# A change to a kernel

A Trainium2 kernel in raw Bass. Each change is traced through the code before it is run; then its result is given, and at the end why.

## The inputs

From the reference program:

~~~python
kernel_name = 'mk_adj_resnorm_d4_adj_r2_ce3f48'
~~~

The reference program's inputs, by name, type and shape:

~~~text
x: float32 [5120, 64]
adj: float32 [5120, 5120]
L0_gnn_W_u: float32 [64, 64]
L0_gnn_diag_u: float32 [2048]
L0_gnn_par_u: float32 [2]
L0_gnn_W_i: float32 [64, 64]
L0_gnn_diag_i: float32 [3072]
L0_gnn_par_i: float32 [2]
L0_gnn_ln_gamma: float32 [64]
L0_gnn_ln_beta: float32 [64]
L2_gnn_W: float32 [128, 64]
L2_gnn_b: float32 [64]
L3_gnn_weight: float32 [4, 64, 64]
L3_gnn_bias: float32 [64]
~~~

## The kernel

This version passes the check below. Lines that stand in the diff are not repeated here, as marked.

~~~python
from contextlib import ExitStack
import concourse.bass as bass
from concourse import mybir
F32 = mybir.dt.float32
F32R = mybir.dt.float32r
ALU = mybir.AluOpType
ACT = mybir.ActivationFunctionType
AX = mybir.AxisListType
P = 128
LN_EPS = 1e-5
L2_EPS = 1e-12
def build(nc, x, adj, w_u, diag_u, par_u, w_i, diag_i, par_i, gamma, beta, l2_w, l2_b, l3_w, l3_b, out):
    N, F = x.shape
    BLK = 512
    NB = N // BLK
    TB = BLK // P
# ... lines 17 to 25 stand in the diff
    assert NB % NAT == 0 and NB % 2 == 0
    at_dram = nc.dram_tensor("a_transposed", [NB, NB, P, TB * BLK], F32, kind="Internal").ap()
    a_blocks = adj.rearrange("(t p) j -> p t j", p=P)
    x_rows = x.rearrange("(t p) f -> p t f", p=P)
    out_rows = out.rearrange("(t p) f -> p t f", p=P)
    ctx = ExitStack()
    with ctx:
        def sb(name, shape, dt=F32):
            return ctx.enter_context(nc.sbuf_tensor(name, shape, dt))
        def pb(name):
            return ctx.enter_context(nc.psum_tensor(name, [P, BLK], F32))
        def sem(name):
            return ctx.enter_context(nc.semaphore(name))
        at_raw = sb("at_raw", [P, NB, TB, BLK])
        at_hi = sb("at_hi", [P, 2 * 2, HT, BLK], F32R)
# ... lines 41 to 48 stand in the diff
        y_turned = sb("y_turned", [P, BLK])
        x_turned = sb("x_turned", [F, BLK])
        ta, tb_ = (sb(f"temp{k}", [P, TB, F]) for k in range(2))
        stats = sb("stats", [P, TB, nc.vector.BN_STATS_DIM])
        mean_var = sb("mean_var", [P, TB, nc.vector.BN_AGGR_DIM])
        row_sum = sb("row_sum", [P, TB])
        power_in = sb("power_in", [P, TB])
        power_out = sb("power_out", [P, TB])
        ident = sb("ident", [P, P])
        ident2 = sb("ident2", [P, F])
        w0 = sb("w0", [F, 2, F])
        w2x = sb("w2x", [F, 2, F])
        w3x = sb("w3x", [F, 2, F])
        twice = sb("twice", [P, 4, F])
        diag_flat = sb("diag_flat", [NT, P])
        diag = sb("diag", [P, NT])
        par = sb("par", [P, 2, 2])
        par_prod = sb("par_prod", [P, 2])
        vec = sb("vec", [P, 4, F])
# ... lines 68 to 84 stand in the diff
        x_loaded = sem("x_loaded")
        x_reloaded = sem("x_reloaded")
        ident_ready = sem("ident_ready")
        diag_turned = sem("diag_turned")
        xt_ready = sem("xt_ready")
        xt_copied = sem("xt_copied")
        xw_ready = sem("xw_ready")
        xw_used = sem("xw_used")
        nat_loaded = [sem(f"nat_loaded{k}") for k in range(NAT)]
        nat_summed = sem("nat_summed")
        u_added = sem("u_added")
        u_copied = sem("u_copied")
        u_back = sem("u_back")
        u_ready = sem("u_ready")
        turned = sem("turned")
        at_evacuated = sem("at_evacuated")
        at_stored = [sem(f"at_stored{k}") for k in range(NB)]
        hi_ready = sem("hi_ready")
        lo_ready = sem("lo_ready")
        multiplied = sem("multiplied")
# ... lines 105 to 112 stand in the diff
        pow_ready = sem("pow_ready")
        rows_ready = sem("rows_ready")
        out_ready = sem("out_ready")
        stored = sem("stored")
        block = ctx.enter_context(nc.Block())
        N_CONSTS = 22
        N_ROOTS = 6 * NB
        X_TIMES = (1, 2)
        def at(s, r):
            return r if s % 2 == 0 else NB - 1 - r
        blocks = []
        after = {}
        def then(*what):
            after.setdefault(len(blocks) - 1, []).append(what)
        for s in range(SWEEPS):
            ends, begins = s > 0, s < SWEEPS - 1
            if ends and s > 0:
                then("turn", s, 0)
            head = HEAD[s]
            if ends and begins:
                for r in range(1, head + 1):
                    blocks += [(s, r, q, True, False) for q in range(r)]
                    then("turn", s, r)
                for r in range(head + 1):
                    blocks += [(s, r, q, False, True) for q in range(r + 1)]
                    then("keep", s, r)
                for r in range(head + 1, NB):
                    blocks += [(s, r, q, True, True) for q in range(r - 1)]
                    if r - 1 > head:
                        blocks += [(s, r - 1, r - 1, False, True)]
                        then("keep", s, r - 1)
                    blocks += [(s, r, r - 1, True, True)]
                    then("turn", s, r)
                blocks += [(s, NB - 1, NB - 1, False, True)]
                then("keep", s, NB - 1)
            else:
# ... lines 149 to 160 stand in the diff
            def load(j, i):
                n = NB * j + i
                if not (isinstance(j, int) and j == 0 and i < NAT):
                    sp.wait_ge(u_added, n - NAT + 1)
                    sp.wait_ge(nat_summed, n - NAT + 1)
                sp.dma_start(nat[:, i % NAT], a_blocks[:, i * TB:(i + 1) * TB, bass.ds(j * BLK, BLK)])\
                    .then_inc(nat_loaded[i % NAT], 16)
            for i in range(NB):
                load(0, i)
            with sp.Fori(1, NB) as j:
                for i in range(NB):
# ... lines 172 to 181 stand in the diff
                sp.wait_ge(out_ready, r + 1)
                i = at(SWEEPS - 1, r)
                sp.dma_start(out_rows[:, i * TB:(i + 1) * TB, :], rows[:, i * TB:(i + 1) * TB, :])\
                    .then_inc(stored, 16)
            sp.wait_ge(stored, 16 * NB)
        @block.gpsimd
        def _(pool):
            nc.gpsimd.memset(ident[:, :], 0.0).then_inc(ident_ready, 1)
            pool.wait_ge(ident_ready, 1)
            nc.gpsimd.affine_select(out=ident[:, :], in_=ident[:, :], compare_op=ALU.not_equal, fill=1.0,
                                    base=0, pattern=[[-1, P]], channel_multiplier=1).then_inc(ident_ready, 1)
            with pool.Fori(0, N_ROOTS) as n:
                pool.wait_ge(var_ready, n + 1)
                nc.gpsimd.tensor_tensor(power_out[:, :], power_in[:, :], minus_half[:, :], ALU.pow)\
                    .then_inc(pow_ready, 1)
        @block.scalar
        def _(act):
            def const(dst, src):
                act.dma_start(dst, src).then_inc(consts_loaded, 16)
            const(diag_flat[0:UT, :], diag_u.rearrange("(t p) -> t p", p=P))
            const(diag_flat[UT:NT, :], diag_i.rearrange("(t p) -> t p", p=P))
            const(par[:, 0, :], par_u.partition_broadcast(P))
            const(par[:, 1, :], par_i.partition_broadcast(P))
            const(w0[:, 0, :], w_u)
            const(w0[:, 1, :], w_i)
            for k, v in enumerate((gamma, beta, l2_b, l3_b)):
                const(vec[:, k, :], v.partition_broadcast(P))
            const(w2x[:, 0, :], l2_w[0:F, :])
            const(w2x[:, 1, :], l2_w[F:2 * F, :])
            const(w3x[:, 0, :], l3_w[0])
            const(w3x[:, 1, :], l3_w[2])
            for h in range(2):
                half = slice(h * F, (h + 1) * F)
                const(twice[half, 0, :], l2_w[F:2 * F, :])
                for k in range(1, 4):
                    const(twice[half, k, :], l3_w[k])
            def split_hi(m, raw, slot):
                for h in range(2):
                    act.wait_ge(multiplied, 2 * m + h + 1)
                    nc.scalar.activation(at_hi[:, 2 * slot + h], at_raw[:, raw, h * HT:(h + 1) * HT],
                                         ACT.Copy).then_inc(hi_ready, 1)
            def store(j, i):
                act.wait_ge(at_evacuated, TB * (NB * j + i + 1))
                act.dma_start(at_dram[i, bass.ds(j, 1)].rearrange("o p n -> p (o n)"),
                              at_raw[:, i].rearrange("p t n -> p (t n)")).then_inc(at_stored[i], 16)
            def column(j, first):
                for i in range(NB):
                    if not first:
                        act.wait_ge(at_evacuated, TB * (NB * (j - 1) + i + 1))
                        split_hi(NB * (j - 1) + i, i, i % 2)
                    if i > 0:
                        store(j, i - 1)
                    if not first:
                        act.wait_ge(lo_ready, 2 * (NB * (j - 1) + i + 1))
                        act.wait_ge(at_stored[i], 16 * j)
                    for t in range(TB):
                        act.wait_ge(turned, TB * (NB * j + i) + t + 1)
                        nc.scalar.activation(at_raw[:, i, t, :], ps_t[t][:, :], ACT.Copy)\
                            .then_inc(at_evacuated, 1)
                store(j, NB - 1)
# ... lines 242 to 272 stand in the diff
            pe.wait_ge(ident_ready, 2)
            pe.wait_ge(consts_loaded, 16 * N_CONSTS)
            pe.matmul(ps_back[:, 0:NT], diag_flat[:, :], ident[0:NT, 0:NT], start=True, stop=True)\
                .then_inc(diag_turned, 1)
            pe.wait_ge(x_loaded, 16)
            def turn_x_in(i):
                if i > 0:
                    pe.wait_ge(xt_copied, i)
                for t in range(TB):
                    mm = pe.transpose(ps_xt_in[0:F, t * P:(t + 1) * P], rows[:, i * TB + t, :], ident[:, :])
                mm.then_inc(xt_ready, 1)
            def times_w(i):
                pe.wait_ge(xt_copied, i + 1)
                if i > 0:
                    pe.wait_ge(xw_used, i)
                for t in range(TB):
                    mm = pe.matmul(xw_in[:, t, :], x_turned[:, t * P:(t + 1) * P], w0[:, int(i >= UB), :],
                                   start=True, stop=True)
                mm.then_inc(xw_ready, 1)
            def multiply(m, slot, products):
                for t in range(TB):
                    if t % HT == 0:
                        pe.wait_ge(lo_ready, 2 * m + t // HT + 1)
                    for left, acc, start, stop in products:
                        for half in (at_hi, at_lo):
                            mm = pe.matmul(acc[:, :], left[:, t].rearrange("p h f -> p (h f)"),
                                           half[:, 2 * slot + t // HT, t % HT, :],
                                           start=start and t == 0 and half is at_hi,
                                           stop=stop and t == TB - 1 and half is at_lo)
                    if t % HT == HT - 1:
                        mm.then_inc(multiplied, 1)
            def h_part(j, i):
                m = NB * j + i
                pe.wait_ge(h_free, m + 1)
                multiply(m, i % 2, [(u_split, ps_h[i % 2], True, True)])
            def u_turn_back(j):
                pe.wait_ge(u_copied, j + 1)
                for t in range(TB):
                    mm = pe.matmul(back[:, t, :], y_turned[:, t * P:(t + 1) * P], ident2[:, :],
                                   start=True, stop=True)
                mm.then_inc(u_back, 1)
            def column(j, first):
                for i in range(NB):
                    n = NB * j + i
                    if first and i + 1 < NB:
                        turn_x_in(i + 1)
                    pe.wait_ge(nat_loaded[i % NAT], 32 * j + 16 * (i // NAT + 1))
                    for t in range(TB):
                        if not (first and i == 0):
                            pe.wait_ge(at_evacuated, TB * (n - 1) + t + 1)
                        for c in range(TB):
                            mm = pe.transpose(ps_t[t][:, c * P:(c + 1) * P],
                                              nat[:, i % NAT, c, t * P:(t + 1) * P], ident[:, :])
                        mm.then_inc(turned, 1)
                    if first:
                        if i + 1 < NB:
                            times_w(i + 1)
                        pe.wait_ge(xw_used, i + 1)
                    elif i == 0:
                        pe.wait_ge(u_copied, j)
                    for c in range(TB):
                        side = slice(c % 2 * F, (c % 2 + 1) * F)
                        mm = pe.matmul(ps_u[side, :], rows[:, i * TB + c, :], nat[:, i % NAT, c, :],
                                       start=i == 0 and c < 2, stop=i == NB - 1 and c >= TB - 2)
                    mm.then_inc(u_added, 1)
                    if not first:
                        if i == 0:
                            u_turn_back(j - 1)
                            pe.wait_ge(u_ready, j)
                        else:
                            h_part(j - 1, i - 1)
                if not first:
                    h_part(j - 1, NB - 1)
            turn_x_in(0)
            times_w(0)
            column(0, True)
            with pe.Fori(1, NB) as j:
# ... lines 350 to 364 stand in the diff
                    ((yw[0], ident2[:, :], None), (yw[1], y_w(1), w3x[:, 0, :]), (yw[2], y_w(3), w3x[:, 1, :])),
                    ((yw[0], ident2[:, :], None), (yw[1], y_w(2), None)),
                    ((yw[0], y_w(3), None),))
            def turn_x(s, r):
                i = at(s, r)
# ... lines 370 to 418 stand in the diff
            def split_rows(src, dst_hi, dst_lo):
                V.tensor_copy(dst_hi, src)
                dve.drain()
                return V.tensor_tensor(dst_lo, src, dst_hi.bitcast(F32), ALU.subtract)
            V.memset(minus_half[:, :], -0.5)
            V.memset(part[:, 0:N // 2], 0.0).then_inc(h_free, 1)
            V.memset(part[:, N // 2:N], 0.0).then_inc(h_free, 1)
            dve.wait_ge(consts_loaded, 16 * N_CONSTS)
            dve.wait_ge(ident_ready, 2)
            V.tensor_tensor(ident2[:, :], ident[:, 0:F], ident[:, F:P], ALU.add)
            V.tensor_tensor(par_prod[:, :], par[:, :, 0], par[:, :, 1], ALU.mult)
            dve.drain()
            dve.wait_ge(diag_turned, 1)
            V.tensor_scalar(diag[:, 0:UT], ps_back[:, 0:UT], par_prod[:, 0:1], None, ALU.mult)
            V.tensor_scalar(diag[:, UT:NT], ps_back[:, UT:NT], par_prod[:, 1:2], None, ALU.mult)
            dve.drain()
            def make_e(i):
                tiles = slice(i * TB, (i + 1) * TB)
                dve.wait_ge(xt_ready, i + 1)
                V.tensor_copy(x_turned[:, :], ps_xt_in[0:F, :]).then_inc(xt_copied, 1)
                dve.wait_ge(xw_ready, i + 1)
                V.tensor_tensor(ta[:, :, :], xw_in,
                                diag[:, tiles].unsqueeze(2).broadcast_to([P, TB, F]), ALU.mult)
                dve.drain()
                V.tensor_tensor(rows[:, tiles, :], rows[:, tiles, :], ta[:, :, :], ALU.add).then_inc(xw_used, 1)
                dve.drain()
            def split_lo_half(m, raw, slot, h):
                dve.wait_ge(hi_ready, 2 * m + h + 1)
                V.tensor_tensor(at_lo[:, 2 * slot + h], at_raw[:, raw, h * HT:(h + 1) * HT],
                                at_hi[:, 2 * slot + h].bitcast(F32), ALU.subtract).then_inc(lo_ready, 1)
            def split_lo(m, raw):
                for h in range(2):
                    split_lo_half(m, raw, raw % 2, h)
            def add_h(j, i):
                m = NB * j + i
                dve.wait_ge(multiplied, 2 * m + 6)
                cols = slice(i * BLK, (i + 1) * BLK)
                V.tensor_tensor(part[:, cols], part[:, cols], ps_h[i % 2][:, :], ALU.add).then_inc(h_free, 1)
            def copy_u(j):
                dve.wait_ge(u_added, NB * j + NB)
                V.tensor_copy(y_turned[:, :], ps_u[:, :]).then_inc(u_copied, 1)
            def split_u(j):
                dve.wait_ge(u_back, j + 1)
                split_rows(back, u_split[:, :, 0, :], u_split[:, :, 1, :]).then_inc(u_ready, 1)
            def column(j, first):
                for i in range(NB):
                    if first and i + 1 < NB:
                        make_e(i + 1)
                    if not first:
                        if i == 0:
                            copy_u(j - 1)
                        split_lo(NB * (j - 1) + i, i)
                        if i == 0:
                            split_u(j - 1)
                        else:
                            add_h(j - 1, i - 1)
                    dve.wait_ge(nat_loaded[i % NAT], 32 * j + 16 * (i // NAT + 1))
                    V.reduce_sum(row_part[:, i * TB:(i + 1) * TB, bass.ds(j, 1)].rearrange("p t o -> p (t o)"),
                                 nat[:, i % NAT], AX.X).then_inc(nat_summed, 1)
                if not first:
                    add_h(j - 1, NB - 1)
            make_e(0)
            column(0, True)
            with dve.Fori(1, NB) as j:
                column(j, False)
            copy_u(NB - 1)
            split_lo(BLOCKS - NB, 0)
            split_u(NB - 1)
            dve.drain()
            V.reduce_sum(inv_deg[:, :], row_part[:, :, :], AX.X)
            dve.drain()
            V.tensor_scalar(inv_deg[:, :], inv_deg[:, :], 1.0, 1.0, ALU.add, ALU.max)
            dve.drain()
            V.reciprocal(inv_deg[:, :], inv_deg[:, :])
            roots = [0]
            def ask_power():
                dve.drain().then_inc(var_ready, 1)
                roots[0] += 1
                return roots[0]
            def over_rows(v):
                return v.unsqueeze(2).broadcast_to([P, TB, F])
            def vec_rows(k):
                return vec[:, k, :].unsqueeze(1).broadcast_to([P, TB, F])
            def rows_of(t, i):
                return t[:, i * TB:(i + 1) * TB]
            def norm(src, dst):
                for t in range(TB):
                    V.bn_stats(stats[:, t, :], src[:, t, :])
                dve.drain()
                for t in range(TB):
                    V.bn_aggr(mean_var[:, t, :], stats[:, t, :])
# ... lines 510 to 528 stand in the diff
                V.tensor_tensor(ta[:, :, :], tb_[:, :, :], vec_rows(1), ALU.add)
                dve.drain()
# ... lines 531 to 540 stand in the diff
                dve.drain().then_inc(y_used, 1)
                V.reduce_sum(row_sum[:, :], ta[:, :, :], AX.X)
# ... lines 543 to 588 stand in the diff
                dve.drain()
# ... lines 590 to 600 stand in the diff
                dve.wait_ge(y_back, n + 1)
# ... lines 602 to 609 stand in the diff
            for i in range(NB):
                dve.wait_ge(multiplied, 2 * (BLOCKS - NB + i) + 6)
                if i > 0:
                    dve.wait_ge(y_back, i)
                V.tensor_tensor(y_turned[:, :], part[:, i * BLK:(i + 1) * BLK], ps_h[i % 2][:, :], ALU.add)
                dve.drain().then_inc(hy_ready, 1)
# ... lines 616 to 646 stand in the diff
    import numpy as np
    import concourse.bacc as bacc
    from concourse.bass_utils import run_bass_kernel_spmd
    nc = bacc.Bacc("TRN2", target_bir_lowering=False, num_devices=1)
    arrays, args = {}, []
    for name in _INS:
        a = np.ascontiguousarray(inputs[name])
        arrays[f"in_{name}"] = a
        args.append(nc.dram_tensor(f"in_{name}", a.shape, mybir.dt.from_np(a.dtype), kind="ExternalInput").ap())
    out = nc.dram_tensor("out_0", arrays["in_x"].shape, F32, kind="ExternalOutput").ap()
    build(nc, *args, out)
    r = run_bass_kernel_spmd(nc, [arrays], core_ids=[0])
    return r.results[0]["out_0"]
~~~

## The check

Each version is built for the chip and then run in the instruction-level simulator with its race detector on. The run must end, and the outputs must be finite and agree with the reference within bounds. A version can fail by a data race, a semaphore race, a deadlock, NaN or inf, wrong values, a read of memory that it has not written, or a refusal by the build. The simulator fills memory that was never written with NaN and refuses most reads of bytes that still belong to an earlier tile. The race detector takes semaphore waits and drains, with what follows from them, as order. Queue order serves between TensorE's matmuls and transposes, except in the row-tile case below; on another engine it does not order a compute instruction's write after an earlier compute instruction's read, whatever the distance. It also counts as data races, when nothing orders them, two engines on one PSUM bank and 32-partition quadrant, reads included; two matmuls from different row tiles of one tiling mode into one bank and quadrant; and two Pool instructions in which different Q7 cores both read or both write the same 16 partitions, the cores being counted from each operand's start partition. A wait on an engine's compute instruction covers its earlier compute instructions. Most reads of SBUF or PSUM bytes last written under another tensor's name are refused, padding included.

## Change 1, to the kernel above

~~~diff
--- before.py
+++ after.py
@@ -17,9 +17,9 @@
     NT = N // P
     UB = diag_u.shape[0] // BLK
     UT = UB * TB
-    RING = 8
+    RING = NB
     SWEEPS = 6
-    HEAD = (0, 3, 3, 2, 2, 0)
+    HEAD = (0, 2, 2, 1, 1, 0)
     HT = TB // 2
     NAT = 5
     BLOCKS = NB * NB
@@ -41,8 +41,6 @@
         at_lo = sb("at_lo", [P, 2 * 2, HT, BLK], F32R)
         rows = sb("rows", [P, NT, F])
         part = sb("part", [P, N])
-        l3_sum = at_raw[:, RING:NB].rearrange("p s t n -> p (s t n)")[:, 0:NT * F]\
-            .rearrange("p (t f) -> p t f", t=NT)
         row_part = sb("row_part", [P, NT, NB])
         inv_deg = sb("inv_deg", [P, NT])
         u_split = sb("u_split", [P, TB, 2, F], F32R)
@@ -68,17 +66,19 @@
         minus_half = sb("minus_half", [P, TB])
         with nc.sbuf_tensor("nat", [P, NAT, TB, BLK], F32) as nat:
             pass
-        xs = [sb(f"xs{k}", [P, NT, 2, F], F32R) for k in range(2)]
+        vectors = sb("vectors", [P, NT, 2, F])
+        l3_sum = sb("l3_sum", [P, NT, F])
         ps_t = [pb(f"ps_turn{k}") for k in range(TB)]
         ps_u = pb("ps_u")
         ps_h = [pb(f"ps_h{k}") for k in range(2)]
         ps_back = pb("ps_back")
         back = ps_back[:, 0:TB * F].rearrange("p (t f) -> p t f", t=TB)
-        ps_y = ps_u
-        ps_z = ps_h
-        yw = [ps_t[k][:, 0:TB * F].rearrange("p (t f) -> p t f", t=TB) for k in range(3)]
+        ps_both = [ps_u, ps_back]
+        ps_single = [ps_h, [ps_u, ps_t[2]]]
+        yw = [ps_t[k // 2][:, k % 2 * TB * F:(k % 2 + 1) * TB * F].rearrange("p (t f) -> p t f", t=TB)
+              for k in range(4)]
         ps_xt = ps_t[3]
-        xa = back
+        xa = yw[3]
         ps_xt_in = ps_h[0]
         xw_in = ps_h[1][:, 0:TB * F].rearrange("p (t f) -> p t f", t=TB)
         consts_loaded = sem("consts_loaded")
@@ -105,8 +105,10 @@
         h_free = sem("h_free")
         hy_ready = sem("hy_ready")
         raw_loaded = [sem(f"raw_loaded{k}") for k in range(RING)]
-        z_copied = sem("z_copied")
-        y_copied = sem("y_copied")
+        block_done = sem("block_done")
+        single_copied = sem("single_copied")
+        kept = sem("kept")
+        y_added = sem("y_added")
         y_back = sem("y_back")
         y_used = sem("y_used")
         var_ready = sem("var_ready")
@@ -149,12 +151,27 @@
                 for r in range(0 if begins else 1, NB):
                     blocks += [(s, r, q, ends, begins) for q in range(r + begins)]
                     then("keep" if begins else "turn", s, r)
-        def opens(b, what):
-            return blocks[b][what] and not any(c[:2] == blocks[b][:2] and c[what] for c in blocks[:b])
-        def closes(b, what):
-            return blocks[b][what] and not any(c[:2] == blocks[b][:2] and c[what] for c in blocks[b + 1:])
-        def done(b):
-            return 4 + 2 * (BLOCKS + b + 1)
+        turns = {}
+        for b, events in sorted(after.items()):
+            for what, s, r in events:
+                if what == "turn":
+                    turns.setdefault(b + (4 <= r < NB - 1), []).append((s, r))
+        def sums(b):
+            s, r, q, ends, begins = blocks[b]
+            if ends and begins:
+                return [("y", s, r), ("z", s, r)]
+            if begins and (s == 0 or q == r):
+                return [("single", s, r)]
+            return [("y" if ends else "z", s, r)]
+        sums_of = [sums(b) for b in range(len(blocks))]
+        def opens(b):
+            return not any(sums_of[b][0] in c for c in sums_of[:b])
+        def closes(b):
+            return not any(sums_of[b][0] in c for c in sums_of[b + 1:])
+        def half(k):
+            return slice(k % 2 * F, (k % 2 + 1) * F)
+        def y_parts(s):
+            return half(s - 1) if s < SWEEPS - 1 else slice(0, P)
         @block.sync
         def _(sp):
             sp.dma_start(rows[:, :, :], x_rows).then_inc(x_loaded, 16)
@@ -172,10 +189,14 @@
                     load(j, i)
             sp.wait_ge(u_added, BLOCKS)
             sp.dma_start(rows[:, :, :], x_rows).then_inc(x_reloaded, 16)
-            for s in at_stored:
-                sp.wait_ge(s, 16 * NB)
             for b, (s, r, q, _, _) in enumerate(blocks):
-                sp.wait_ge(lo_ready, 2 * (BLOCKS + b - RING + 1 if b >= RING else BLOCKS - NB + b + 1))
+                if s == 0 and q == 0:
+                    sp.wait_ge(at_stored[r], 16 * NB)
+                if b >= RING:
+                    sp.wait_ge(block_done, b - RING + 1)
+                else:
+                    sp.wait_ge(lo_ready, 2 * (BLOCKS - NB + b + 1))
+                    sp.wait_ge(at_stored[b], 16 * NB)
                 sp.dma_start(at_raw[:, b % RING].rearrange("p t n -> p (t n)"), at_dram[at(s, r), at(s, q)])\
                     .then_inc(raw_loaded[b % RING], 16)
             for r in range(NB):
@@ -242,31 +263,30 @@
             column(0, True)
             with act.Fori(1, NB) as j:
                 column(j, False)
+            def keep_single(b, s, r):
+                act.wait_ge(block_done, b + 1)
+                act.wait_ge(y_back, NB * s + r + 1)
+                i = at(s, r)
+                nc.scalar.activation(part[:, i * BLK:(i + 1) * BLK], ps_single[s == 0][r % 2][:, :],
+                                     ACT.Copy).then_inc(single_copied, 1)
+            keeps_0 = [(b, s, r) for b in range(len(blocks)) for what, s, r in after.get(b, ())
+                       if what == "keep" and s == 0]
             for i in range(NB):
                 act.wait_ge(at_evacuated, TB * (BLOCKS - NB + i + 1))
                 split_hi(BLOCKS - NB + i, i, i % 2)
-            def copies(b):
+                if i >= 3:
+                    keep_single(*keeps_0[i - 3])
+            for keep in keeps_0[NB - 3:]:
+                keep_single(*keep)
+            for b in range(len(blocks)):
                 for what, s, r in after.get(b, ()):
-                    if what == "keep":
-                        act.wait_ge(multiplied, done(b))
-                        act.wait_ge(y_back, NB * s + r + 1)
-                        i = at(s, r)
-                        nc.scalar.activation(part[:, i * BLK:(i + 1) * BLK], ps_z[(NB * s + r) % 2][:, :], ACT.Copy)\
-                            .then_inc(z_copied, 1)
-                        continue
-                    act.wait_ge(y_back, NB * s + r)
+                    if what == "keep" and s > 0:
+                        keep_single(b, s, r)
+                for s, r in turns.get(b, ()):
                     if s - 1 in X_TIMES:
+                        act.wait_ge(y_back, NB * s + r)
                         act.wait_ge(xt_ready, NB * (s - X_TIMES[0]) + r + 1)
                         nc.scalar.activation(x_turned[:, :], ps_xt[0:F, :], ACT.Copy).then_inc(xt_copied, 1)
-                    if r > 0:
-                        act.wait_ge(multiplied, done(b))
-                        nc.scalar.activation(y_turned[:, :], ps_y[:, :], ACT.Copy).then_inc(y_copied, 1)
-            for b in range(len(blocks)):
-                act.wait_ge(raw_loaded[b % RING], 16 * (b // RING + 1))
-                split_hi(BLOCKS + b, b % RING, b % 2)
-                if b > 0:
-                    copies(b - 1)
-            copies(len(blocks) - 1)
         @block.tensor
         def _(pe):
             pe.sem_inc(multiplied, 4)
@@ -350,15 +370,6 @@
                 column(j, False)
             u_turn_back(NB - 1)
             pe.wait_ge(u_ready, NB)
-            for i in range(NB):
-                h_part(NB - 1, i)
-                pe.wait_ge(hy_ready, i + 1)
-                if i > 0:
-                    pe.wait_ge(y_used, i)
-                for t in range(TB):
-                    mm = pe.matmul(back[:, t, :], y_turned[:, t * P:(t + 1) * P], ident2[:, :],
-                                   start=True, stop=True)
-                mm.then_inc(y_back, 1)
             y_w = lambda k: twice[:, k, :]
             TURN = (((yw[0], ident2[:, :], None),),
                     ((yw[0], y_w(0), w2x[:, 1, :]), (xa, None, w2x[:, 0, :])),
@@ -370,49 +381,82 @@
                 pe.wait_ge(rows_ready, NB * s - r)
                 pe.wait_ge(y_used, NB * s + r)
                 for t in range(TB):
-                    mm = pe.transpose(ps_xt[0:F, t * P:(t + 1) * P], rows[:, i * TB + t, :], ident[:, :])
+                    mm = pe.transpose(ps_xt[0:F, t * P:(t + 1) * P], vectors[:, i * TB + t, (s - 1) % 2, :],
+                                      ident[:, :])
                 mm.then_inc(xt_ready, 1)
             def turn(s, r):
                 i = at(s, r)
-                pe.wait_ge(z_copied, NB * s - r)
+                if r > 0:
+                    pe.wait_ge(y_added, (NB - 1) * (s - 1) + r)
+                else:
+                    pe.wait_ge(single_copied, NB * s)
+                    if s > 1:
+                        pe.wait_ge(kept, (NB - 1) * (s - 1))
                 if s - 1 in X_TIMES:
                     pe.wait_ge(xt_copied, NB * (s - X_TIMES[0]) + r + 1)
-                if r > 0:
-                    pe.wait_ge(y_copied, (NB - 1) * (s - 1) + r)
                 pe.wait_ge(y_used, NB * s + r)
                 for dst, w_product, w_x in TURN[s - 1]:
                     for t in range(TB):
-                        cols = slice(t * P, (t + 1) * P)
                         terms = []
                         if w_product is not None:
                             terms.append((part[:, i * BLK + t * P:i * BLK + (t + 1) * P], w_product))
-                            if r > 0:
-                                terms.append((y_turned[:, cols], w_product))
                         if w_x is not None:
-                            terms.append((x_turned[:, cols], w_x))
+                            terms.append((x_turned[:, t * P:(t + 1) * P], w_x))
                         for n, (left, right) in enumerate(terms):
                             mm = pe.matmul(dst[:, t, :], left, right, start=n == 0, stop=n == len(terms) - 1)
                 mm.then_inc(y_back, 1)
-            for b, (s, r, q, ends, begins) in enumerate(blocks):
-                for what, s_, r_ in after.get(b, ()):
-                    if what == "turn" and s_ - 1 in X_TIMES:
-                        turn_x(s_, r_)
-                products = []
-                j = at(s, q) * TB
+            def multiply_block(b):
+                s, r, q, ends, begins = blocks[b]
+                pe.wait_ge(raw_loaded[b % RING], 16 * (b // RING + 1))
                 if ends:
                     pe.wait_ge(rows_ready, NB * s - q)
-                    if opens(b, 3) and (NB - 1) * (s - 1) + r > 1:
-                        pe.wait_ge(y_copied, (NB - 1) * (s - 1) + r - 1)
-                    products.append((xs[(s - 1) % 2][:, j:j + TB], ps_y, opens(b, 3), closes(b, 3)))
                 if begins:
                     pe.wait_ge(rows_ready, NB * s + q + 1)
-                    if opens(b, 4) and NB * s + r > 1:
-                        pe.wait_ge(z_copied, NB * s + r - 1)
-                    products.append((xs[s % 2][:, j:j + TB], ps_z[(NB * s + r) % 2], opens(b, 4), closes(b, 4)))
-                multiply(BLOCKS + b, b % 2, products)
-                for what, s_, r_ in after.get(b, ()):
-                    if what == "turn":
-                        turn(s_, r_)
+                start, stop = opens(b), closes(b)
+                if start and sums_of[b][0][0] == "single":
+                    if NB * s + r > 1:
+                        pe.wait_ge(single_copied, NB * s + r - 1)
+                elif start:
+                    two_before = (NB - 1) * (s - 1) + r - 2
+                    if two_before > 0:
+                        pe.wait_ge(y_added, two_before)
+                        pe.wait_ge(kept, min(two_before, (NB - 1) * (SWEEPS - 2)))
+                which = s - 1 if ends else s
+                for t in range(TB):
+                    tile = at(s, q) * TB + t
+                    left = vectors[:, tile, which % 2, :]
+                    first, last = start and t == 0, stop and t == TB - 1
+                    if ends and begins:
+                        left = vectors[:, tile].rearrange("p h f -> p (h f)")
+                        acc = ps_both[r % 2][:, :]
+                    elif sums_of[b][0][0] == "single" or s == SWEEPS - 1:
+                        bank = ps_both[r % 2] if ends else ps_single[s == 0][r % 2]
+                        acc = bank[half(t), :]
+                        first, last = start and t < 2, stop and t >= TB - 2
+                    else:
+                        acc = ps_both[r % 2][half(which), :]
+                    mm = pe.matmul(acc, left, at_raw[:, b % RING, t, :], start=first, stop=last)
+                mm.then_inc(block_done, 1)
+            row_0 = [[b for b in range(len(blocks)) if blocks[b][:2] == (0, r)] for r in range(NB)]
+            for i in range(NB):
+                h_part(NB - 1, i)
+                for b in row_0[i - 2] if i >= 2 else ():
+                    multiply_block(b)
+                pe.wait_ge(hy_ready, i + 1)
+                if i > 0:
+                    pe.wait_ge(y_used, i)
+                for t in range(TB):
+                    mm = pe.matmul(back[:, t, :], y_turned[:, t * P:(t + 1) * P], ident2[:, :],
+                                   start=True, stop=True)
+                mm.then_inc(y_back, 1)
+            for b in range(len(blocks)):
+                for s, r in turns.get(b, ()):
+                    if s - 1 in X_TIMES:
+                        turn_x(s, r)
+                if not (blocks[b][0] == 0 and blocks[b][1] < NB - 2):
+                    multiply_block(b)
+                for s, r in turns.get(b, ()):
+                    turn(s, r)
         @block.vector
         def _(dve):
             V = nc.vector
@@ -510,19 +554,17 @@
                 dve.drain()
                 V.tensor_scalar(power_in[:, :], mean_var[:, :, 1], LN_EPS, None, ALU.add)
                 n = ask_power()
-                yield
                 dve.wait_ge(pow_ready, n)
                 for t in range(TB):
                     V.tensor_scalar(dst[:, t, :], src[:, t, :], mean_var[:, t, 0:1], power_out[:, t:t + 1],
                                     ALU.subtract, ALU.mult)
                 dve.drain()
-            def split_vectors(src, k, i):
-                hi, lo = rows_of(xs[k % 2], i)[:, :, 0, :], rows_of(xs[k % 2], i)[:, :, 1, :]
-                split_rows(src, hi, lo).then_inc(rows_ready, 1)
+            def vectors_of(k, i):
+                return rows_of(vectors, i)[:, :, k % 2, :]
             def end_l0(i):
                 x_i = rows_of(rows, i)
                 dve.wait_ge(y_back, i + 1)
-                yield from norm(back, ta)
+                norm(back, ta)
                 dve.drain().then_inc(y_used, 1)
                 V.tensor_tensor(tb_[:, :, :], ta[:, :, :], vec_rows(0), ALU.mult)
                 dve.drain()
@@ -531,10 +573,10 @@
                 V.scalar_tensor_tensor(out=tb_[:, :, :], in0=x_i, scalar=2.0, in1=ta[:, :, :],
                                        op0=ALU.mult, op1=ALU.add)
                 dve.drain()
-                yield from norm(tb_, x_i)
-                split_vectors(x_i, 0, i)
+                norm(tb_, vectors_of(0, i))
+                dve.drain().then_inc(rows_ready, 1)
             def end_l1(i, n):
-                x_i = rows_of(rows, i)
+                x_i = vectors_of(0, i)
                 dve.wait_ge(y_back, n + 1)
                 V.tensor_tensor(ta[:, :, :], yw[0], x_i, ALU.mult)
                 V.tensor_scalar(tb_[:, :, :], x_i, 0.9, 1.0, ALU.mult, ALU.add)
@@ -543,46 +585,40 @@
                 dve.drain()
                 V.tensor_scalar(row_sum[:, :], row_sum[:, :], 0.01, None, ALU.mult)
                 dve.drain()
-                yield
                 V.tensor_tensor(ta[:, :, :], tb_[:, :, :], over_rows(row_sum[:, :]), ALU.subtract)
                 dve.drain()
-                yield from norm(ta, x_i)
-                split_vectors(x_i, 1, i)
+                norm(ta, vectors_of(1, i))
+                dve.drain().then_inc(rows_ready, 1)
             def end_l2(i, n):
-                x_i = rows_of(rows, i)
+                x_i = vectors_of(1, i)
                 dve.wait_ge(y_back, n + 1)
                 V.tensor_tensor(ta[:, :, :], yw[0], over_rows(rows_of(inv_deg, i)), ALU.mult)
                 dve.drain()
                 V.tensor_tensor(tb_[:, :, :], xa, ta[:, :, :], ALU.add)
                 dve.drain().then_inc(y_used, 1)
-                yield
                 V.tensor_tensor(ta[:, :, :], tb_[:, :, :], vec_rows(2), ALU.add)
                 dve.drain()
                 V.tensor_scalar(tb_[:, :, :], ta[:, :, :], 0.0, None, ALU.max)
                 dve.drain()
-                yield
                 V.tensor_tensor(ta[:, :, :], tb_[:, :, :], tb_[:, :, :], ALU.mult)
                 dve.drain()
                 V.reduce_sum(row_sum[:, :], ta[:, :, :], AX.X)
                 dve.drain()
                 V.tensor_scalar(power_in[:, :], row_sum[:, :], L2_EPS * L2_EPS, None, ALU.max)
                 root = ask_power()
-                yield
                 dve.wait_ge(pow_ready, root)
                 V.tensor_tensor(ta[:, :, :], tb_[:, :, :], over_rows(power_out[:, :]), ALU.mult)
                 dve.drain()
                 V.tensor_tensor(tb_[:, :, :], ta[:, :, :], x_i, ALU.add)
                 dve.drain()
-                yield
-                yield from norm(tb_, x_i)
-                split_vectors(x_i, 2, i)
+                norm(tb_, vectors_of(2, i))
+                dve.drain().then_inc(rows_ready, 1)
             def end_t1(i, n):
                 dve.wait_ge(y_back, n + 1)
-                split_vectors(yw[0], 3, i)
+                V.tensor_copy(vectors_of(3, i), yw[0]).then_inc(rows_ready, 1)
                 total = rows_of(l3_sum, i)
-                V.tensor_tensor(total, yw[1], rows_of(rows, i), ALU.add)
-                dve.drain()
-                yield
+                V.tensor_tensor(total, yw[1], vectors_of(2, i), ALU.add)
+                dve.drain()
                 V.tensor_tensor(total, total, yw[2], ALU.subtract)
                 dve.drain().then_inc(y_used, 1)
                 V.tensor_tensor(total, total, vec_rows(3), ALU.add)
@@ -590,11 +626,8 @@
             def end_t2(i, n):
                 total = rows_of(l3_sum, i)
                 dve.wait_ge(y_back, n + 1)
-                V.scalar_tensor_tensor(out=ta[:, :, :], in0=yw[0], scalar=2.0, in1=rows_of(rows, i),
-                                       op0=ALU.mult, op1=ALU.subtract)
-                dve.drain()
-                split_vectors(ta[:, :, :], 4, i)
-                yield
+                V.scalar_tensor_tensor(out=vectors_of(4, i), in0=yw[0], scalar=2.0, in1=vectors_of(2, i),
+                                       op0=ALU.mult, op1=ALU.subtract).then_inc(rows_ready, 1)
                 V.scalar_tensor_tensor(out=total, in0=yw[1], scalar=2.0, in1=total, op0=ALU.mult, op1=ALU.add)
                 dve.drain().then_inc(y_used, 1)
             def end_l3(i, n):
@@ -602,8 +635,7 @@
                 V.scalar_tensor_tensor(out=ta[:, :, :], in0=yw[0], scalar=2.0, in1=rows_of(l3_sum, i),
                                        op0=ALU.mult, op1=ALU.add)
                 dve.drain().then_inc(y_used, 1)
-                yield
-                yield from norm(ta, rows_of(rows, i))
+                norm(ta, rows_of(rows, i))
                 dve.drain().then_inc(out_ready, 1)
             ENDS = (end_l1, end_l2, end_t1, end_t2, end_l3)
             dve.wait_ge(x_reloaded, 16)
@@ -616,31 +648,25 @@
                 dve.drain().then_inc(h_free, 1)
                 if i + 1 < NB:
                     split_lo(BLOCKS - NB + i + 1, i + 1)
-                for _ in end_l0(i):
-                    pass
-            def last_before(t, s, r):
-                needs = [b for b in range(t + 1, len(blocks)) if blocks[b][0] == s and blocks[b][2] == r
-                         and blocks[b][4]]
-                turns = [b for b in range(t + 1, len(blocks)) if any(a[0] == "turn" for a in after.get(b, ()))]
-                return min(needs[:1] + turns[:1] + [len(blocks)]) - 1
-            waiting, OVER = [], object()
+                end_l0(i)
             for b in range(len(blocks)):
-                while any(b > last + 2 for last, _ in waiting):
-                    for _ in waiting.pop(0)[1]:
-                        pass
-                for h in range(2):
-                    split_lo_half(BLOCKS + b, b % RING, b % 2, h)
-                    if waiting and next(waiting[0][1], OVER) is OVER:
-                        waiting.pop(0)
-                for what, s, r in after.get(b - 1, ()):
+                for what, s, r in after.get(b, ()):
+                    if r == 0 or (what == "keep" and s == 0):
+                        continue
+                    i = at(s, r)
+                    parts = y_parts(s) if what == "turn" else half(s)
+                    cols = slice(i * BLK, (i + 1) * BLK)
+                    dve.wait_ge(block_done, b + 1)
                     if what == "turn":
-                        waiting.append((last_before(b - 1, s, r), ENDS[s - 1](at(s, r), NB * s + r)))
-            for what, s, r in after.get(len(blocks) - 1, ()):
-                if what == "turn":
-                    waiting.append((0, ENDS[s - 1](at(s, r), NB * s + r)))
-            for _, end in waiting:
-                for _ in end:
-                    pass
+                        dve.wait_ge(single_copied, NB * s - r)
+                        if (NB - 1) * (s - 1) - r > 0:
+                            dve.wait_ge(kept, (NB - 1) * (s - 1) - r)
+                    else:
+                        dve.wait_ge(single_copied, NB * s + r + 1)
+                    V.tensor_tensor(part[parts, cols], part[parts, cols], ps_both[r % 2][parts, :], ALU.add)\
+                        .then_inc(y_added if what == "turn" else kept, 1)
+                for s, r in turns.get(b, ()):
+                    ENDS[s - 1](at(s, r), NB * s + r)
 _INS = ["x", "adj", "L0_gnn_W_u", "L0_gnn_diag_u", "L0_gnn_par_u", "L0_gnn_W_i", "L0_gnn_diag_i", "L0_gnn_par_i",
         "L0_gnn_ln_gamma", "L0_gnn_ln_beta", "L2_gnn_W", "L2_gnn_b", "L3_gnn_weight", "L3_gnn_bias"]
 def kernel(**inputs):
~~~

### Trace

1. The hunks in order.
 - Constants: `RING = NB`, smaller `HEAD`.
 - `l3_sum` leaves `at_raw`; `xs` (F32R) gives way to `vectors` and `l3_sum` where `nat` lay.
 - PSUM: `ps_both`, `ps_single`, four `yw` on `ps_t[0]` and `ps_t[1]`; `xa` moves.
 - Semaphores: `block_done`, `single_copied`, `kept` and `y_added` replace `z_copied` and `y_copied`.
 - Host lists: `turns`, `sums`, `opens`, `closes`, `half`, `y_parts`.
 - SP: new waits before the reload of `at_raw`.
 - ACT: `keep_single` is interleaved with the last `split_hi` calls; the sweep splits go.
 - PE: fp32 `multiply_block`; row 0-sweep blocks enter the `h_part` loop.
 - DVE: generators become plain calls; the waiting list becomes direct adds into `part`.

2. Sizes. `assert NB % NAT == 0 and NB % 2 == 0` with `NAT = 5` makes NB a multiple of 10. `at_raw` takes 8 KiB per block, so 20 blocks would take 160 KiB, and with `at_hi`, `at_lo` and `nat` exceed the usable SBUF. So NB = 10, BLOCKS = 100, NT = 40, and F = 64. The old `xs` took 2 × 20 KiB. The new `vectors` takes 40·2·64·4 = 20480 bytes and `l3_sum` 10240, together 30 KiB inside the 40 KiB that `nat` had. Space closes.

3. Who writes `vectors` before the first read, and is `nat` finished? `norm(tb_, vectors_of(0, i))` writes them on DVE after `dve.wait_ge(x_reloaded, 16)`. SP starts that load after `sp.wait_ge(u_added, BLOCKS)`, and DVE's own `nat` sums are covered by its drains. `multiply_block` waits for `rows_ready` of NB·s + q + 1. `l3_sum` is first written in `end_t1`. These close.

4. PSUM sharing. Could row 1 of sweep s overwrite row 9 of sweep s − 1, both in `ps_both[1]`? The wait in `multiply_block` asks only for 9(s−1) − 1, which covers row 8. PE first runs `turn(s, 0)`, however, which waits for `kept` at 9(s−1), and the previous sweep's `turn` for r = 9 waited for its `y_added`. Row 1 of s = 1 follows `y_used` ≥ 10, so `end_l0` has read `back`. `ps_single[1]` uses `ps_u` (freed by `u_copied`) and `ps_t[2]`, whose last ACT copy precedes `split_hi` for 90 on ACT and so is covered by `lo_ready`.
 Operands: each DVE op takes one PSUM input, and the matmuls write 64-partition halves, as `ps_u[side, :]` did. These close.

5. `part` counts. For a turn add at (s, r), the column was kept at row 9 − r of sweep s − 1. It needs `single_copied` ≥ 10(s−1) + 10 − r, which is `NB * s - r`, and `kept` ≥ 9(s−1) − r; both are waited. `keep_single` waits for `y_back` at NB·s + r + 1, so the PE read of that column is over. Consistent.

6. Can the new interleave in the last column make progress? PE's loop is, for each i: `h_part(NB - 1, i)`, then `for b in row_0[i - 2] if i >= 2 else ()` with `multiply_block(b)`, then `pe.wait_ge(hy_ready, i + 1)`, then the matmuls into `back` with `.then_inc(y_back, 1)`. Sweep 0 gives row r the blocks q = 0..r, so row 0 is b = 0, row 1 is b = 1–2, row 2 is b = 3–5, and row 3 is b = 6–9.
 SP loads block b < 10 after `sp.wait_ge(lo_ready, 2 * (BLOCKS - NB + b + 1))`. Hence b = 0 needs 182 (m = 90 split), b = 5 needs 192 (m = 95), b = 6 needs 194 (m = 96), b = 7 needs 196 (m = 97), and b = 9 needs 200.

7. The early trips. DVE calls `split_lo(BLOCKS - NB, 0)` before the loop, then in trip i: wait for `multiplied` of m = 90 + i, add, `hy_ready`, `split_lo(BLOCKS - NB + i + 1, i + 1)`, `end_l0(i)`. `end_l0(i)` opens with `dve.wait_ge(y_back, i + 1)`.
 - i = 2: PE needs b = 0 and `lo_ready` 182, long met.
 - i = 3: b = 1, 2 need up to 186, that is m = 92, split in DVE trip 1. Met.
 - i = 4: b = 3–5 need up to 192, that is m = 95, split in DVE trip 4. That trip needs `multiplied` for m = 94, posted by the `h_part` just before, and `y_back` 4, already posted. ACT reaches `split_hi(95)` after keeping row 1, whose blocks ran in PE trip 3. Its highest wait on `multiplied`, 192, is 4 + 2·94, posted with m = 93. Met.
 So b = 5 arrives with no slack to spare.

8. Trip i = 5. PE completes `h_part(9, 5)`, m = 95, and enters row 3: b = 6, 7, 8, 9. DVE trip 5 sees `multiplied` for m = 95, posts `hy_ready` 6, and splits m = 96. ACT can supply `hi_ready` for 96 because m = 94 is multiplied. `lo_ready` becomes 194, SP loads b = 6, and PE multiplies it.
 For b = 7 SP waits for `lo_ready` 196. The two increments belong to `split_lo(97, 7)`, in DVE trip 6. DVE is still in trip 5, in `end_l0(5)`, at `dve.wait_ge(y_back, 6)`. Only PE's `back` matmuls of i = 5 raise `y_back` to 6, and they stand after the row 3 loop. PE meanwhile sits at `pe.wait_ge(raw_loaded[b % RING], 16 * (b // RING + 1))` with b = 7, that is `raw_loaded[7]` ≥ 16.

9. Does another line break that circle? `lo_ready` is raised only in `split_lo_half`, and the sweep-time calls to it are removed. `raw_loaded[7]` is raised only by SP's load of b = 7. `y_back` stands at 5, from i = 0..4; its other source, `turn`, comes later in PE's program. `end_l0` no longer yields, and its wait on `y_back` precedes all else. The circle is PE → SP → DVE → PE, made of real waits, and no timing avoids it.

10. Weighing. The PSUM, SBUF and count checks close, and no build fault shows in the printed lines. The wait circle at i = 5 is certain on every schedule and is met before any sweep after sweep 0. The forecast is a hang, with PE at `raw_loaded[7]`, SP at `lo_ready` 196 and DVE at `y_back` 6.

Verdict before the run: it deadlocks (chance of passing: 4 in 100).

### Result

The version deadlocked.

~~~text
DeadlockException: Deadlock detected!
simulate(): machine quiescent with 10 timeline(s) still parked — deadlock:
  Core 0: PE waits for SP, SP waits for DVE, DVE waits for PE.
  The program has branches, so an instruction said to be still to come may never run.
  Core 0: PE is stuck at I-2821 (EventSemaphore, just before kernel.py:438): raw_loaded7 (Sem143) is 0 and must be >= 16. SP I-199 (DMACopy, kernel.py:200) would add 16, but comes 1 instruction after I-198, where SP is stuck; 32 more instructions would add to it.
  Core 0: SP is stuck at I-198 (EventSemaphore, just before kernel.py:200): lo_ready (Sem132) is 194 and must be >= 196. DVE I-6567 (TensorTensor, kernel.py:491) would add 1, but comes 46 instructions after I-6517, where DVE is stuck; 5 more instructions would add to it.
  Core 0: DVE is stuck at I-6517 (BNStats, kernel.py:550): y_back (Sem150) is 5 and must be >= 6. PE I-2843 (Matmult, kernel.py:449) would add 1, but comes 19 instructions after I-2821, where PE is stuck; 54 more instructions would add to it.
  Core 0: PL is stuck at I-884 (TensorTensor, kernel.py:216): var_ready (Sem152) is 10 and must be >= 11. DVE I-6528 (Drain, just before kernel.py:559) w
~~~

## Trying a fix

Steps 8 and 9 found this: PE awaits raw_loaded7, SP awaits lo_ready 196 at 194, DVE awaits y_back 6 at 5. The repair must let b = 7 reuse a slot already multiplied. `RING = NB` forbids that; seven slots are the most that trip 5 has freed.

~~~diff
--- before.py
+++ after.py
@@ -18,5 +18,5 @@
     UB = diag_u.shape[0] // BLK
     UT = UB * TB
-    RING = NB
+    RING = 7
     SWEEPS = 6
     HEAD = (0, 2, 2, 1, 1, 0)
~~~

Block 6 needs lo_ready 194, which the message shows reached. Blocks 7 to 9 reuse slots 0 to 2 after block_done 1 to 3, posted by PE trips 2 and 3. Later rows only need block_done. The at_stored waits for rows and slots 0 to 6 remain, raw_loaded counts follow RING, and space is unchanged. The risk is a hidden race or wrong value in the rewritten sweeps, which never ran; their counts appear consistent. Chance of passing: 82 in 100.

The patched version passed the check.

The pass confirms that seven slots open the circle. The patched version was not run on a chip. It cures the fault and gives up part of the change: slots 7 to 9 stay idle through all sweeps, so fewer blocks can be loaded ahead. "Later rows only need block_done" is false: `sp.wait_ge(at_stored[r], 16 * NB)` also holds each sweep-0 row's first load. The try's "which never ran" is also too wide: blocks 0 to 6 of sweep 0 ran before the hang. Its "must let b = 7 reuse a slot" is too strict: the rows from row 3 on could instead stay behind the `h_part` loop, with ACT's `keep_single` calls moved to match. That was not run. Moving DVE's `y_back` wait alone would not do: ACT reaches `split_hi` for m = 97 only after `keep_single` of row 3, which waits for `block_done` 10, and so for b = 7 to 9.

## Why change 1 failed

The rule comes from the code's own waits: a reload inside the `h_part` loop may need only slots whose split does not depend on anything that PE posts after its wait for that reload. Before the change that loop held no sweep blocks, so it needed no reload. A chip would hang too: the Trainium skill's page "Debugging Trainium Hangs" lists unsatisfiable waits as a cause.

The trace in hindsight. Steps 6 to 9 decided it, and the message confirms the trip and the block. Step 9 is false in "`raw_loaded[7]` is raised only by SP's load of b = 7": with `raw_loaded[b % RING]` and RING = 10, blocks 17, 27 and so on raise it as well, and the message counts 32 more. They stand later in the same stuck SP program, so the circle holds. The same step's "its other source, `turn`" leaves out the `back` matmuls of i = 6 to 9; with 50 turns they make the message's 54.

Step 4 is too wide in "the matmuls write 64-partition halves": for a block that both ends and begins, `acc = ps_both[r % 2][:, :]` covers all 128 partitions. This does not touch the verdict.

The trace named no second fault. The failing run stopped before it could test all of steps 2 to 5; the patched version keeps the lines they rest on and passed.

To carry over. When work is moved into an earlier loop, list, for each trip, the buffer slot its loads first need and the trip in which another engine frees that slot. If that engine must first wait for something that comes after the wait for those loads, as here the end of the trip, the wait closes a circle.
